# A change to a kernel

A Trainium2 kernel in Tile for eight cores. Each change is traced through the code before it is run; then its result is given, and at the end why.

## The inputs

From the reference program:

~~~python
kernel_name = 'mk_macaron_d1_jaxref_r8_c31123'
_drawn_inputs = setup_float32
def setup_float32(seed: int=0):
    np.random.seed(seed)
    _w = jnp.asarray
    def _L0_attn_setup():
        import jax, jax.numpy as jnp
        import numpy as np
        HIDDEN = 128
        HEADS = 16
        HEAD_DIM = HIDDEN // HEADS
        key = jax.random.key(0)
        ks = jax.random.split(key, 9)
        s = 1.0 / np.sqrt(HIDDEN)
        def lin(kw, kb):
            W = jax.random.uniform(kw, (HIDDEN, HIDDEN), jnp.float32, -s, s)
            b = jax.random.uniform(kb, (HIDDEN,), jnp.float32, -s, s)
            return (W, b)
        Wq, bq = lin(ks[0], ks[1])
        Wk, bk = lin(ks[2], ks[3])
        Wv, bv = lin(ks[4], ks[5])
        Wo, bo = lin(ks[6], ks[7])
        x = jax.random.normal(ks[8], (2, 256, HIDDEN), jnp.float32)
        return {'x': x, 'Wq': Wq, 'bq': bq, 'Wk': Wk, 'bk': bk, 'Wv': Wv, 'bv': bv, 'Wo': Wo, 'bo': bo}
    _L0_attn_in = _L0_attn_setup()
    def _L0_ffn_setup():
        import jax, jax.numpy as jnp
        import numpy as np
        K = 2
        key = jax.random.key(0)
        ks = jax.random.split(key, 7)
        B, S, D, E = (2, 256, 128, 8)
        H = 4 * D
        sd = 1.0 / np.sqrt(D)
        sh = 1.0 / np.sqrt(H)
        return {'x': jax.random.normal(ks[0], (B, S, D), jnp.float32), 'Wr': jax.random.normal(ks[1], (D, E), jnp.float32) * sd, 'br': jax.random.normal(ks[2], (E,), jnp.float32) * sd, 'W1': jax.random.normal(ks[3], (E, D, H), jnp.float32) * sd, 'b1': jax.random.normal(ks[4], (E, H), jnp.float32) * sd, 'W2': jax.random.normal(ks[5], (E, H, D), jnp.float32) * sh, 'b2': jax.random.normal(ks[6], (E, D), jnp.float32) * sh}
    _L0_ffn_in = _L0_ffn_setup()
    _d = {'L0_attn_x': _L0_attn_in['x'], 'L0_attn_Wq': _L0_attn_in['Wq'], 'L0_attn_bq': _L0_attn_in['bq'], 'L0_attn_Wk': _L0_attn_in['Wk'], 'L0_attn_bk': _L0_attn_in['bk'], 'L0_attn_Wv': _L0_attn_in['Wv'], 'L0_attn_bv': _L0_attn_in['bv'], 'L0_attn_Wo': _L0_attn_in['Wo'], 'L0_attn_bo': _L0_attn_in['bo'], 'L0_ffn_Wr': _L0_ffn_in['Wr'], 'L0_ffn_br': _L0_ffn_in['br'], 'L0_ffn_W1': _L0_ffn_in['W1'], 'L0_ffn_b1': _L0_ffn_in['b1'], 'L0_ffn_W2': _L0_ffn_in['W2'], 'L0_ffn_b2': _L0_ffn_in['b2']}
    _x0 = _d['L0_attn_x']
    _d['L0_attn_x'] = jax.random.normal(jax.random.fold_in(jax.random.key(0), 1), (8, 512, 128), dtype=_x0.dtype)
    del _x0
    return _d
def setup_float32(seed=0):
    import zlib
    import numpy as np
    out = dict(_drawn_inputs(seed))
    spreads = {}
    factors = {'L0_attn_Wq': 2.751, 'L0_attn_bq': 8.0, 'L0_attn_Wk': 2.67, 'L0_attn_bk': 8.0}
    for name, (base, spread) in spreads.items():
        noise = np.random.default_rng([zlib.crc32(name.encode()), seed]).standard_normal(out[name].shape)
        drawn = base * np.exp(spread * noise) if base else spread * noise
        out[name] = jnp.asarray(drawn.astype(out[name].dtype))
    for name, factor in factors.items():
        out[name] = (out[name] * factor).astype(out[name].dtype)
    return out
def setup_inputs():
    return {k: jnp.asarray(v).astype(jnp.bfloat16) for k, v in setup_float32(0).items()}
~~~

## The kernel

This version passes the check below. Lines that stand in the diff are not repeated here, as marked.

~~~python
import numpy as np
from concourse import mybir, bass
F32 = mybir.dt.float32
BF = mybir.dt.bfloat16
I32 = mybir.dt.int32
ACTF = mybir.ActivationFunctionType
OP = mybir.AluOpType
AX = mybir.AxisListType
ET = mybir.EngineType
P = 128
E = 8
S = 512
SCALE = float(1.0 / np.sqrt(8))
BOUND = 60.0
def input_shard_spec():
    return {"L0_attn_x": (("core_a", "core_b", "hbm"), None, None)}
def run(first, *others):
    while True:
        for _ in range(first[1]):
            try:
                next(first[0])
            except StopIteration:
                return
        for gen, n in others:
            for _ in range(n):
                next(gen, None)
def kernel(tc, ins, outs):
# ... lines 28 to 40 stand in the diff
        xs = bp.tile([P, 4, P], BF, name="xs")
        nc.sync.dma_start(out=xs[:], in_=g("attn_x")[0].rearrange("(p c) d -> p c d", c=4))
        ident = cp.tile([P, P], BF, name="ident")
        identf = cp.tile([P, P], F32, name="identf")
        warm = cp.tile([P, 512], BF, name="warm")
        b1p = cp.tile([P, 512], BF, name="b1p")
# ... lines 47 to 59 stand in the diff
        wr = cp.tile([P, E], BF, name="wr")
        brb = cp.tile([P, E], BF, name="brb")
        w1 = bp.tile([P, E, 512], BF, name="w1")
        w2 = bp.tile([P, E, 4, P], BF, name="w2")
        w1v = g("ffn_W1").rearrange("e d h -> d e h")
        w2v = g("ffn_W2").rearrange("e (p c) d -> p e c d", c=4)
        nc.scalar.dma_start(out=b1p[0:8], in_=g("ffn_b1")[:, :])
        nc.scalar.dma_start(out=wr[:], in_=g("ffn_Wr")[:, :])
        nc.scalar.dma_start(out=brb[:], in_=g("ffn_br")[:].partition_broadcast(P))
        for i in range(4):
            nc.sync.dma_start(out=w1[:, 2 * i:2 * i + 2], in_=w1v[:, 2 * i:2 * i + 2])
        for i in range(4):
            nc.sync.dma_start(out=w2[:, 2 * i:2 * i + 2], in_=w2v[:, 2 * i:2 * i + 2])
            if i == 0:
                nc.sync.dma_start(out=b2p[0:8], in_=g("ffn_b2")[:, :])
        wqkvo = bp.tile([P, 4, P], BF, name="wqkvo")
        bvb = cp.tile([P, P], BF, name="bvb")
        bob = cp.tile([P, P], BF, name="bob")
        for i, n in enumerate(["Wq", "Wk", "Wv", "Wo"]):
            nc.sync.dma_start(out=wqkvo[:, i], in_=g("attn_" + n)[:, :])
        nc.sync.dma_start(out=brow[0:1], in_=g("attn_bq")[:].rearrange("(o p) -> o p", o=1))
        nc.sync.dma_start(out=brow[1:2], in_=g("attn_bk")[:].rearrange("(o p) -> o p", o=1))
        nc.sync.dma_start(out=bvb[:], in_=g("attn_bv")[:].partition_broadcast(P))
        nc.sync.dma_start(out=bob[:], in_=g("attn_bo")[:].partition_broadcast(P))
# ... lines 84 to 95 stand in the diff
        x1b = bp.tile([P, 4, P], F32, name="x1b")
        x2 = bp.tile([P, 4, P], F32, name="x2")
        kT = bp.tile([P, S], BF, name="kT")
        qc = bp.tile([P, S], BF, name="qc")
        qT = bp.tile([P, 4, S], BF, name="qT")
        fin = bp.tile([P, 4, P], BF, name="fin")
        wrc = cp.tile([P, E], F32, name="wrc")
        bT = cp.tile([P, 2], F32, name="bT")
        wT = bp.tile([P, 4, P], BF, name="wT")
        w1c = bp.tile([P, E, 512], BF, name="w1c")
        mx = cp.tile([P, 4], F32, name="mx")
        flag = cp.tile([P, 1], I32, name="flag")
        def prep_w1(e):
            pc = ps("up", (P, 512), F32, "pc")
# ... lines 110 to 119 stand in the diff
            for c in range(n):
# ... lines 121 to 136 stand in the diff
            if plus:
                nc.vector.tensor_scalar(xT[:], pt[:], plus, None, OP.add)
# ... lines 139 to 152 stand in the diff
            sc = wp.tile(bc, F32, name=f"sc{n}")
            m8 = wp.tile([P, n, 8], F32, name=f"m8{n}")
            ex = wp.tile(bc, F32, name=f"ex{n}")
            pe = wp.tile(bc, F32, name=f"pe{n}")
            sm = wp.tile([P, n], F32, name=f"sm{n}")
            for c in range(n):
                nc.vector.scalar_tensor_tensor(sc[:, c], pr[:, c], rs[:, c:c + 1], brb[:], OP.mult, OP.add)
# ... lines 160 to 188 stand in the diff
                        nc.tensor.matmul(pb[:, i], sel[:, e0 + i], wgT[:], start=True, stop=True)
                    i = 0
                    while i < m:
                        k = i
                        while k < m and ((e0 + k) in act) == ((e0 + i) in act):
                            k += 1
                        d = wb[:, e0 + i:e0 + k]
                        if (e0 + i) in act:
                            nc.vector.tensor_tensor(d, pb[:, i:k], xo[:].unsqueeze(1).to_broadcast([P, k - i, N]), OP.mult)
                        else:
                            nc.scalar.copy(d, pb[:, i:k])
                        i = k
                    yield
            def up(e):
                hts[e] = hT = wp.tile([P, 4, N], BF, name=f"hT{n}", bufs=4)
                rhs = wb[:, e] if e in act else xo[:]
                for k0 in range(0, 4, kk):
                    ph = ps(phtag, (P, kk, N), F32, "ph")
                    for k in range(kk):
                        nc.tensor.matmul(ph[:, k], w1c[:, e, (k0 + k) * P:(k0 + k + 1) * P], rhs, start=True, stop=True)
                    d = hT[:, k0:k0 + kk]
                    if e in act or e in late:
                        nc.scalar.activation(d, ph[:], ACTF.Relu)
                    else:
                        nc.vector.scalar_tensor_tensor(d, ph[:], 0.0, wb[:, e].unsqueeze(1).to_broadcast([P, kk, N]),
                                                       OP.max, OP.mult)
                    yield
            def down(e):
                if "acc" not in box:
                    box["acc"] = ps("acc", (P, n, P), F32)
                    for c in range(n):
                        nc.tensor.matmul(box["acc"][:, c], wgT[:, c * P:(c + 1) * P], b2p[:], start=(c == 0), stop=False,
                                         skip_group_check=True)
                acc = box["acc"]
                for k in range(4):
                    for c in range(n):
                        nc.tensor.matmul(acc[:, c], hts[e][:, k, c * P:(c + 1) * P], w2[:, e, k],
                                         start=False, stop=(k == 3 and e == E - 1), skip_group_check=True)
            if not late:
                yield from weights()
            for e in range(E):
                yield from up(e)
                if late and e == late[-1]:
                    yield from weights()
                    for l in late:
                        nc.vector.tensor_tensor(hts[l][:], hts[l][:], wb[:, l].unsqueeze(1).to_broadcast([P, 4, N]), OP.mult)
                        if l != e:
                            down(l)
                elif e and e - 1 not in late[:-1]:
                    down(e - 1)
                    yield
# ... lines 240 to 252 stand in the diff
        def qkv(h):
            cs = slice(2 * h, 2 * h + 2)
            ts = slice(h * 256, (h + 1) * 256)
            src = x1[:, cs]
            rs, mv = ln_stats(src, 2)
            nc.gpsimd.tensor_tensor(x1b[:, cs], src, bob[:].unsqueeze(1).to_broadcast([P, 2, P]), OP.add)
# ... lines 259 to 273 stand in the diff
                                    bvb[:].rearrange("p (h d) -> p h d", d=8).unsqueeze(1).to_broadcast([P, 2, 16, 8]), OP.add)
            sq = wp.tile([P, 2, 256], BF, name="sq")
# ... lines 276 to 284 stand in the diff
            nc.vector.tensor_tensor(m2[:], mx[:, 0:2], mx[:, 2:4], OP.max)
# ... lines 286 to 292 stand in the diff
            def __init__(self, c0, n):
# ... lines 294 to 310 stand in the diff
                    self.po = ps("po", (P, self.n, 16, 9), F32)
                for gi in range(4):
                    for jj, j in enumerate(js):
                        h = 4 * gi + j
                        for c in range(self.n):
                            nc.tensor.matmul(self.po[:, c, h], pT[:, gi, jj, c * P:(c + 1) * P], vaug[:, kc, h],
                                             start=self.first, stop=(kc == 3), skip_group_check=True)
                            self.first = False
            def steps(self, kcs, last=False, pairs=False):
                m = 4 // self.n
                for kc in kcs:
                    for j0 in range(0, 4, m):
                        u = self.scores(kc, list(range(j0, j0 + m)), pairs)
                        if self.pend is not None:
                            self.values(*self.pend)
                        self.pend = u
                        yield
                if last:
                    self.values(*self.pend)
                    yield
            def project(self):
                n, po = self.n, self.po
                cs = slice(self.c0, self.c0 + n)
                ri = wp.tile([P, n, 16], F32, name=f"ri{n}")
                nc.vector.reciprocal(ri[:], po[:, :, :, 8])
                on = wp.tile([P, n, P], BF, name=f"on{n}")
# ... lines 337 to 349 stand in the diff
                yield
        def exact_attention():
            with tc.For_i(0, 4, 1) as c:
                with tc.For_i(0, 16, 1) as h:
                    qh = wp.tile([P, P], BF, name="qh")
# ... lines 355 to 361 stand in the diff
                    nc.vector.tensor_scalar(m[:], m[:], -SCALE, None, OP.mult)
# ... lines 363 to 374 stand in the diff
                    nc.vector.tensor_scalar(oslow[:].rearrange("p c d -> p (c d)")[:, bass.ds(c * P + h * 8, 8)], po[:],
                                            rsum[:], None, OP.mult)
        A, B = {}, {}
        maskj = cp.tile([P, 4], F32, name="maskj")
# ... lines 379 to 406 stand in the diff
                                        axis=AX.XY, op=OP.add)
# ... lines 408 to 418 stand in the diff
                yield
            rp = rest_of_prologue()
# ... lines 421 to 427 stand in the diff
            a0, a1, a2 = Attn(0, 2), Attn(2, 1), Attn(3, 1)
            run((qkv(0), 1), (fB, 2))
# ... lines 430 to 436 stand in the diff
            drain(a0s)
            check()
            run((a0.steps([2], False, True), 1))
            val = nc.values_load(flag[0:1, 0:1], engines=[ET.PE, ET.Activation, ET.DVE, ET.Pool, ET.SP], min_val=0, max_val=1)
            with tc.If(val != 0):
                exact_attention()
# ... lines 443 to 467 stand in the diff
            def down(e):
# ... lines 469 to 474 stand in the diff
                hT = wp.tile([P, 4, P], BF, name="hTl", bufs=8)
                hts.append(hT)
                if e % 2:
                    nc.vector.tensor_scalar(hT[:], ph[:], 0.0, None, OP.max)
                else:
# ... lines 480 to 499 stand in the diff
            with tc.collective(replica_groups=[list(range(8))], shared_outs=[recv[:]], sems=1) as cc:
                (rsem,) = cc.sems
                cc.remote_dma_broadcast_einops(recv[:], fin[:, lo:hi], remote_sem=rsem, repeat="R p c d -> S p R c d")
                cc.wait_inc(rsem, 16, acquire=[recv[:]])
            nc.sync.dma_start(out=ov[:, :, lo:hi], in_=recv[:])
~~~

## The check

Each version is built for the chip and then run in the instruction-level simulator with its race detector on. The run must end, and the outputs must be finite and agree with the reference within bounds. A version can fail by a data race, a semaphore race, a deadlock, NaN or inf, wrong values, a read of memory that it has not written, or a refusal by the build. The simulator fills memory that was never written with NaN and refuses most reads of bytes that still belong to an earlier tile. Tile gives a tile its slot at its first write; tiles of one tag take their slots in the order in which the code first writes them, while other ready work may be reordered; a deadlock over slots is found when the kernel is built.

## Change 1, to the kernel above

~~~diff
--- before.py
+++ after.py
@@ -28,13 +28,13 @@
     nc = tc.nc
     out = outs[0]
     g = lambda n: ins["L0_" + n]
-    nc.scalar.preload_act_table_set("natural_log_exp_and_others")
+    nc.scalar.preload_act_table_set("exp_and_others")
     with (
         tc.sbuf_pool(name="const", bufs=1) as cp,
         tc.sbuf_pool(name="big", bufs=1) as bp,
         tc.sbuf_pool(name="work", bufs=2) as wp,
     ):
-        BANKS = {"S": 1, "up": 4, "ph": 2, "acc": 1, "po": 1, "y": 1}
+        BANKS = {"S": 2, "up": 4, "ph": 2, "ch": 2, "acc": 1, "po": 1, "y": 1}
         phase = {}
         def ps(tag, shape, dt=F32, name=None):
             return phase["pool"].tile(list(shape), dt, name=name or tag, tag=tag, bufs=BANKS[tag])
@@ -47,13 +47,15 @@
         b2p = cp.tile([P, P], BF, name="b2p")
         brow = cp.tile([P, P], BF, name="brow")
         onesb = cp.tile([P, P], BF, name="onesb")
-        eps = cp.tile([P, 1], F32, name="eps")
+        ebase = cp.tile([P, 1], F32, name="ebase")
+        mhalf = cp.tile([P, 1], F32, name="mhalf")
         nc.vector.memset(ident[:], 1.0)
+        nc.vector.memset(b1p[:], 0.0)
         nc.vector.memset(warm[:], 0.0)
         nc.gpsimd.affine_select(out=ident[:], in_=ident[:], pattern=[[-1, P]], compare_op=OP.is_equal,
                                 fill=0.0, base=0, channel_multiplier=1)
-        nc.vector.memset(b1p[:], 0.0)
-        nc.vector.memset(eps[:], 1e-5)
+        nc.vector.memset(ebase[:], float(np.e))
+        nc.vector.memset(mhalf[:], -0.5)
         nc.vector.memset(b2p[:], 0.0)
         nc.vector.memset(brow[:], 0.0)
         nc.vector.memset(onesb[:], 1.0)
@@ -84,12 +86,8 @@
         sel = cp.tile([P, E, P], BF, name="sel")
         nc.gpsimd.tensor_copy(sel[:], ident[:, 0:E].unsqueeze(2).to_broadcast([P, E, P]))
         cent = cp.tile([P, P], BF, name="cent")
-        nc.vector.tensor_scalar(cent[:], ident[:], -1.0 / P, None, OP.add)
         b1s = cp.tile([P, 512], BF, name="b1s")
-        nc.vector.tensor_scalar(b1s[:], b1p[:], 1.0 / P, None, OP.mult)
         wgp = cp.tile([P, 8, P], BF, name="wgp")
-        nc.gpsimd.memset(wgp[:, 0:4], 0.0)
-        nc.gpsimd.tensor_copy(identf[:], ident[:])
         vaug = bp.tile([P, 4, 16, 9], BF, name="vaug")
         oslow = bp.tile([P, 4, P], BF, name="oslow")
         x1 = bp.tile([P, 4, P], F32, name="x1")
@@ -110,10 +108,7 @@
             nc.tensor.matmul(pc[:], sel[:, e], b1s[:], start=True, stop=False)
             nc.tensor.matmul(pc[:], cent[:], w1[:, e], start=False, stop=True)
             d, s_ = w1c[:, e].rearrange("p (c i) -> p c i", c=4), pc[:].rearrange("p (i c) -> p c i", c=4)
-            if e in (1, 3, 4, 5):
-                nc.vector.tensor_copy(d, s_)
-            else:
-                nc.scalar.copy(d, s_)
+            nc.scalar.copy(d, s_)
         def ln_stats(src, n):
             st = wp.tile([P, n, 6], F32, name=f"st{n}")
             mv = wp.tile([P, n, 2], F32, name=f"mv{n}")
@@ -121,16 +116,16 @@
                 nc.vector.bn_stats(st[:, c], src[:, c])
             for c in range(n):
                 nc.vector.bn_aggr(mv[:, c], st[:, c])
-            lv = wp.tile([P, n], F32, name=f"lv{n}")
-            nc.scalar.activation(lv[:], mv[:, :, 1], ACTF.Ln, bias=eps[:])
+            ve = wp.tile([P, n], F32, name=f"ve{n}")
+            nc.gpsimd.tensor_scalar(ve[:], mv[:, :, 1], 1e-5, None, OP.add)
             rs = wp.tile([P, n], F32, name=f"rs{n}")
-            nc.scalar.activation(rs[:], lv[:], ACTF.Exp, scale=-0.5)
+            nc.gpsimd.tensor_tensor(rs[:], ve[:], mhalf[:].to_broadcast([P, n]), OP.pow)
             return rs, mv
         def normalized_T(src, n, rs, mv, plus, name):
             xn = wp.tile([P, n, P], BF, name=f"xn{n}")
             for c in range(n):
                 nc.vector.tensor_scalar(xn[:, c], src[:, c], mv[:, c, 0:1], rs[:, c:c + 1], OP.subtract, OP.mult)
-            pt = ps("ph", (P, n * P), BF, "pt")
+            pt = ps("ch", (P, n * P), BF, "pt")
             for c in range(n):
                 nc.tensor.transpose(pt[:, c * P:(c + 1) * P], xn[:, c], ident[:])
             xT = wp.tile([P, n * P], BF, name=name + str(n))
@@ -139,14 +134,18 @@
             else:
                 nc.vector.tensor_copy(xT[:], pt[:])
             return xT
-        def router(src, n, c0, rs, f32, res):
-            pt = ps("ph", (P, n * P), F32 if f32 else BF, "ptr")
+        def router_in(src, n, f32):
+            pt = ps("ch", (P, n * P), F32 if f32 else BF, "ptr")
             for c in range(n):
                 nc.tensor.transpose(pt[:, c * P:(c + 1) * P], src[:, c], (identf if f32 else ident)[:])
             xT = wp.tile([P, n * P], F32, name=f"xT{n}{f32}")
-            nc.scalar.copy(xT[:], pt[:])
-            yield
-            pr = ps("ph", (P, n, E), F32, "pr")
+            if f32:
+                nc.vector.tensor_copy(xT[:], pt[:])
+            else:
+                nc.scalar.copy(xT[:], pt[:])
+            return xT
+        def router(xT, n, c0, rs, f32, res, direct):
+            pr = ps("ch", (P, n, E), F32, "pr")
             for c in range(n):
                 nc.tensor.matmul(pr[:, c], xT[:, c * P:(c + 1) * P], wrc[:], start=True, stop=True)
             bc = [P, n, E]
@@ -160,29 +159,34 @@
             for c in range(n):
                 nc.vector.max(m8[:, c], sc[:, c])
             nc.vector.tensor_tensor(ex[:], sc[:], m8[:, :, 0:1].to_broadcast(bc), OP.subtract)
-            nc.scalar.activation(ex[:], ex[:], ACTF.Exp)
+            nc.gpsimd.tensor_tensor(ex[:], ebase[:].unsqueeze(2).to_broadcast(bc), ex[:], OP.pow)
             nc.vector.tensor_tensor(pe[:], sc[:], m8[:, :, 1:2].to_broadcast(bc), OP.is_ge)
             nc.vector.tensor_tensor(pe[:], pe[:], ex[:], OP.mult)
             nc.vector.tensor_reduce(out=sm[:], in_=pe[:], axis=AX.X, op=OP.add)
             nc.vector.reciprocal(sm[:], sm[:])
-            res["w"] = w = wp.tile(bc, F32, name=f"w{n}{f32}")
-            nc.vector.scalar_tensor_tensor(w[:], pe[:], 0.5, sm[:].unsqueeze(2).to_broadcast(bc), OP.mult, OP.mult)
             wg = wgp[:, (4 if f32 else 0) + c0:(4 if f32 else 0) + c0 + n]
-            nc.gpsimd.tensor_copy(wg[:, :, 0:E], w[:])
-            yield
-            pw = ps("ph", (P, n * P), BF, "pw")
+            if direct:
+                w = wg[:, :, 0:E]
+            else:
+                res["w"] = w = wp.tile(bc, F32, name=f"w{n}{f32}")
+            nc.vector.scalar_tensor_tensor(w if direct else w[:], pe[:], 0.5, sm[:].unsqueeze(2).to_broadcast(bc), OP.mult, OP.mult)
+            if not direct:
+                nc.gpsimd.tensor_copy(wg[:, :, 0:E], w[:])
+            yield
+            pw = ps("ch", (P, n * P), BF, "pw")
             for c in range(n):
                 nc.tensor.transpose(pw[:, c * P:(c + 1) * P], wg[:, c], ident[:])
-            nc.scalar.copy(res["wgT"][:], pw[:])
+            nc.vector.tensor_copy(res["wgT"][:], pw[:])
             yield
         def ffn(xo, wgT, n, src, dst, act, phtag="ph", late=(), pbtag="ph"):
             N = n * P
-            kk = 512 // N
+            width = {"up": 512, "ph": 256}
+            kk = width[phtag] // N
             hts = {}
             wb = wp.tile([P, E, N], BF, name=f"wb{n}")
             box = {}
             def weights():
-                m = 512 // N
+                m = width[pbtag] // N
                 for e0 in range(0, E, m):
                     pb = ps(pbtag, (P, m, N), F32, "pb")
                     for i in range(m):
@@ -240,13 +244,15 @@
             down(E - 1)
             nc.vector.tensor_tensor(dst, box["acc"][:], src, OP.add)
             yield
-        def head(src, n, c0, f32, res):
+        def head(src, n, c0, f32, res, direct=True):
+            res["wgT"] = wp.tile([P, n * P], BF, name=f"wgT{n}{f32}")
+            xT = router_in(src, n, f32)
+            yield
             rs, mv = ln_stats(src, n)
             yield
             res["xo"] = normalized_T(src, n, rs, mv, 1.0, f"xo{f32}")
             yield
-            res["wgT"] = wp.tile([P, n * P], BF, name=f"wgT{n}{f32}")
-            yield from router(src, n, c0, rs, f32, res)
+            yield from router(xT, n, c0, rs, f32, res, direct)
         def drain(gen):
             for _ in gen:
                 pass
@@ -259,15 +265,16 @@
             yield
             anT = normalized_T(src, 2, rs, mv, 0.0, "anT")
             yield
-            pq = ps("ph", (P, 2, 256), F32, "pq")
-            nc.tensor.matmul(pq[:, 0], wT[:, 0], anT[:], start=True, stop=True)
-            nc.tensor.matmul(pq[:, 1], wT[:, 1], anT[:], start=True, stop=True)
-            nc.scalar.activation(qc[:, ts], pq[:, 0], ACTF.Identity, bias=bT[:, 0:1])
-            nc.vector.tensor_scalar(kT[:, ts], pq[:, 1], bT[:, 1:2], None, OP.add)
+            pq = ps("ch", (P, 256), F32, "pq")
+            nc.tensor.matmul(pq[:], wT[:, 0], anT[:], start=True, stop=True)
+            pk = ps("ch", (P, 256), F32, "pk")
+            nc.tensor.matmul(pk[:], wT[:, 1], anT[:], start=True, stop=True)
+            nc.scalar.activation(qc[:, ts], pq[:], ACTF.Identity, bias=bT[:, 0:1])
+            nc.vector.tensor_scalar(kT[:, ts], pk[:], bT[:, 1:2], None, OP.add)
             for j in range(4):
                 nc.vector.tensor_scalar(qT[:, j, ts], qc[:, ts], maskj[:, j:j + 1], None, OP.mult)
             yield
-            pv = ps("ph", (P, 2, P), F32, "pv")
+            pv = ps("ch", (P, 2, P), F32, "pv")
             for c in range(2):
                 nc.tensor.matmul(pv[:, c], anT[:, c * P:(c + 1) * P], wT[:, 2], start=True, stop=True)
             nc.vector.tensor_tensor(vaug[:, cs, :, 0:8], pv[:].rearrange("p c (h d) -> p c h d", d=8),
@@ -276,9 +283,10 @@
             nc.gpsimd.tensor_tensor(sq[:, 0], qc[:, ts], qc[:, ts], OP.mult)
             nc.gpsimd.tensor_tensor(sq[:, 1], kT[:, ts], kT[:, ts], OP.mult)
             yield
-            pn = ps("ph", (P, 2, 256), F32, "pn")
-            nc.tensor.matmul(pn[:], hblk[:].rearrange("p h d -> p (h d)"), sq[:], start=True, stop=True)
-            nc.vector.tensor_reduce(out=mx[:, 2 * h:2 * h + 2], in_=pn[:], axis=AX.X, op=OP.max)
+            for i in range(2):
+                pn = ps("ch", (P, 256), F32, "pn")
+                nc.tensor.matmul(pn[:], hblk[:].rearrange("p h d -> p (h d)"), sq[:, i], start=True, stop=True)
+                nc.vector.tensor_reduce(out=mx[:, 2 * h + i:2 * h + i + 1], in_=pn[:], axis=AX.X, op=OP.max)
             yield
         def check():
             m2 = wp.tile([P, 2], F32, name="m2")
@@ -286,7 +294,7 @@
             okb = wp.tile([P, 1], BF, name="okb")
             nc.vector.tensor_tensor(m2[:, 0:1], m2[:, 0:1], m2[:, 1:2], OP.mult)
             nc.vector.tensor_scalar(okb[:], m2[:, 0:1], BOUND * BOUND * 8.0, None, OP.is_le)
-            pf = ps("ph", (P, 1), F32, "pf")
+            pf = ps("ch", (P, 1), F32, "pf")
             nc.tensor.matmul(pf[:], onesb[:], okb[:], start=True, stop=True)
             nc.vector.tensor_scalar(flag[:], pf[:], 127.5, None, OP.is_lt)
         class Attn:
@@ -294,17 +302,17 @@
                 self.c0, self.n, self.po, self.pend, self.first = c0, n, None, None, True
             def scores(self, kc, js, pairs):
                 n = self.n
-                sp = ps("S", (P, 4, len(js), n * P), F32, "sp")
-                for grp in ((1, 0), (3, 2)) if pairs else ((3, 0, 1, 2),):
+                sps = [ps("S", (P, 2, len(js), n * P), F32, "sp") for _ in range(2)]
+                for grp in ((0, 1), (2, 3)) if pairs else ((3, 2, 1, 0),):
                     with tc.manual_schedule(engines={ET.PE}):
                         for jj, j in enumerate(js):
                             for gi in grp:
-                                nc.tensor.matmul(sp[:, gi, jj], kT[32 * gi:32 * gi + 32, kc * P:(kc + 1) * P],
+                                nc.tensor.matmul(sps[gi // 2][:, gi % 2, jj], kT[32 * gi:32 * gi + 32, kc * P:(kc + 1) * P],
                                                  qT[32 * gi:32 * gi + 32, j, self.c0 * P:(self.c0 + n) * P],
                                                  start=True, stop=True)
                 pT = wp.tile([P, 4, len(js), n * P], BF, name=f"pT{n}", bufs=4)
-                for gi in range(4):
-                    nc.scalar.activation(pT[:, gi], sp[:, gi], ACTF.Exp, scale=SCALE)
+                for i in range(2):
+                    nc.scalar.activation(pT[:, 2 * i:2 * i + 2], sps[i][:], ACTF.Exp, scale=SCALE)
                 return kc, js, pT
             def values(self, kc, js, pT):
                 if self.po is None:
@@ -337,13 +345,13 @@
                 nc.vector.tensor_tensor(on[:].rearrange("p c (h d) -> p c h d", d=8), po[:, :, :, 0:8],
                                         ri[:].unsqueeze(3).to_broadcast([P, n, 16, 8]), OP.mult)
                 nc.vector.copy_predicated(on[:], flag[:].unsqueeze(2).to_broadcast([P, n, P]), oslow[:, cs])
-                pt = ps("ph", (P, n * P), BF, "pto")
+                pt = ps("ch", (P, n * P), BF, "pto")
                 for c in range(n):
                     nc.tensor.transpose(pt[:, c * P:(c + 1) * P], on[:, c], ident[:])
                 oT = wp.tile([P, n * P], BF, name=f"oT{n}")
                 nc.vector.tensor_copy(oT[:], pt[:])
                 yield
-                pa = ps("ph", (P, n, P), F32, "pa")
+                pa = ps("ch", (P, n, P), F32, "pa")
                 for c in range(n):
                     nc.tensor.matmul(pa[:, c], oT[:, c * P:(c + 1) * P], wT[:, 3], start=True, stop=True)
                 nc.vector.tensor_tensor(x2[:, cs], pa[:], x1b[:, cs], OP.add)
@@ -355,7 +363,7 @@
                     nc.vector.tensor_scalar(qh[:], qc[:, bass.ds(c * P, P)], hsel[:, bass.ds(h, 1)], None, OP.mult)
                     vh = wp.tile([P, 4, 8], BF, name="vh")
                     nc.vector.tensor_copy(vh[:], vaug[:, :, bass.ds(h, 1), 0:8].rearrange("p k o d -> p k (o d)"))
-                    sp = ps("ph", (P, S), F32, "sps")
+                    sp = ps("S", (P, S), F32, "sps")
                     nc.tensor.matmul(sp[:], qh[:], kT[:], start=True, stop=True)
                     m = wp.tile([P, 1], F32, name="m")
                     nc.vector.tensor_reduce(out=m[:], in_=sp[:], axis=AX.X, op=OP.max)
@@ -363,12 +371,12 @@
                     pr = wp.tile([P, S], BF, name="prs")
                     rsum = wp.tile([P, 1], F32, name="rsum")
                     nc.scalar.activation(pr[:], sp[:], ACTF.Exp, scale=SCALE, bias=m[:], accum_out=rsum[:])
-                    pt = ps("ph", (P, S), BF, "pts")
+                    pt = ps("ch", (P, S), BF, "pts")
                     for kc in range(4):
                         nc.tensor.transpose(pt[:, kc * P:(kc + 1) * P], pr[:, kc * P:(kc + 1) * P], ident[:])
                     pT = wp.tile([P, S], BF, name="pTs")
                     nc.vector.tensor_copy(pT[:], pt[:])
-                    po = ps("ph", (P, 8), F32, "pos")
+                    po = ps("ch", (P, 8), F32, "pos")
                     for kc in range(4):
                         nc.tensor.matmul(po[:], pT[:, kc * P:(kc + 1) * P], vh[:, kc], start=(kc == 0), stop=(kc == 3))
                     nc.vector.reciprocal(rsum[:], rsum[:])
@@ -379,28 +387,41 @@
         hsel = cp.tile([P, 16], F32, name="hsel")
         hblk = cp.tile([P, 16, 8], BF, name="hblk")
         with tc.psum_pool(name="ps1", bufs=1, reuse_waits="tile") as phase["pool"]:
-            pwarm = ps("acc", (P, 512), F32, "pwarm")
-            for _ in range(9):
-                nc.tensor.matmul(pwarm[:], warm[:, :P], warm[:], start=True, stop=True)
             hA, hB = head(xs[:, 0:2], 2, 0, False, A), head(xs[:, 2:4], 2, 2, False, B)
-            next(hA)
-            pcw = ps("po", (P, E), F32, "pcw")
-            nc.tensor.matmul(pcw[:], onesb[:], wr[:], start=True, stop=True)
-            nc.vector.scalar_tensor_tensor(wrc[:], pcw[:], -1.0 / P, wr[:], OP.mult, OP.add)
-            prep_w1(0)
-            prep_w1(1)
-            next(hA)
-            drain(hA)
-            prep_w1(2)
-            prep_w1(3)
-            fA = ffn(A["xo"], A["wgT"], 2, xs[:, 0:2], x1[:, 0:2], (3, 5, 7), "up", (0, 1), "up")
-            for _ in range(4):
+            with tc.manual_schedule(engines={ET.PE, ET.Activation, ET.DVE}):
+                pwarm = ps("acc", (P, 512), F32, "pwarm")
+                for _ in range(6):
+                    nc.tensor.matmul(pwarm[:], warm[:, :P], warm[:], start=True, stop=True)
+                nc.vector.tensor_scalar(cent[:], ident[:], -1.0 / P, None, OP.add)
+                next(hA)
+                next(hA)
+                nc.gpsimd.memset(wgp[:, 0:4], 0.0)
+                nc.vector.tensor_scalar(b1s[:], b1p[:], 1.0 / P, None, OP.mult)
+                prep_w1(0)
+                next(hA)
+                pcw = ps("po", (P, E), F32, "pcw")
+                nc.tensor.matmul(pcw[:], onesb[:], wr[:], start=True, stop=True)
+                nc.vector.scalar_tensor_tensor(wrc[:], pcw[:], -1.0 / P, wr[:], OP.mult, OP.add)
+                prep_w1(1)
+                fA = ffn(A["xo"], A["wgT"], 2, xs[:, 0:2], x1[:, 0:2], (4, 6, 7), "up", (0, 1, 2), "up")
                 next(fA)
+                next(fA)
+                next(hA)
+                prep_w1(2)
+                next(fA)
+                next(fA)
+                next(hA)
+                prep_w1(3)
+                next(fA)
+            next(hB)
+            next(hB)
+            next(hB)
             def rest_of_prologue():
                 for e in range(4, 8):
                     prep_w1(e)
                     yield
                 nc.gpsimd.memset(wgp[:, 4:8], 0.0)
+                nc.gpsimd.tensor_copy(identf[:], ident[:])
                 nc.gpsimd.memset(vaug[:], 1.0)
                 nc.gpsimd.memset(oslow[:], 0.0)
                 nc.vector.tensor_reduce(out=maskj[:], in_=ident[:].rearrange("p (g j d) -> p j g d", g=4, j=4),
@@ -408,11 +429,11 @@
                 nc.vector.tensor_reduce(out=hsel[:], in_=ident[:].rearrange("p (h d) -> p h d", d=8), axis=AX.X, op=OP.add)
                 nc.gpsimd.tensor_copy(hblk[:], hsel[:].unsqueeze(2).to_broadcast([P, 16, 8]))
                 yield
-                pb1 = ps("ph", (P, P), BF, "pb1")
+                pb1 = ps("ch", (P, P), BF, "pb1")
                 nc.tensor.transpose(pb1[:], brow[:], ident[:])
                 nc.vector.tensor_copy(bT[:], pb1[:, 0:2])
                 yield
-                ptw = ps("ph", (P, 512), BF, "ptw")
+                ptw = ps("ch", (P, 512), BF, "ptw")
                 for i in range(4):
                     nc.tensor.transpose(ptw[:, i * P:(i + 1) * P], wqkvo[:, i], ident[:])
                 nc.scalar.copy(wT[:].rearrange("p i o -> p (i o)"), ptw[:])
@@ -421,7 +442,7 @@
             run((fA, 1), (rp, 1), (hB, 1))
             drain(rp)
             drain(hB)
-            fB = ffn(B["xo"], B["wgT"], 2, xs[:, 2:4], x1[:, 2:4], (2, 5))
+            fB = ffn(B["xo"], B["wgT"], 2, xs[:, 2:4], x1[:, 2:4], (1, 3, 5), pbtag="up")
             for _ in range(4):
                 next(fB)
         with tc.psum_pool(name="ps2", bufs=1, reuse_waits="tile") as phase["pool"]:
@@ -430,7 +451,7 @@
             a0s = a0.steps([0, 1])
             for _ in range(2):
                 next(a0s)
-                for _ in range(5):
+                for _ in range(7):
                     next(fB, None)
             drain(fB)
             run((qkv(1), 1), (a0s, 1))
@@ -443,25 +464,29 @@
             run((a0.steps([3], True, True), 1))
             C, D, F = {}, {}, {}
             a1s, a2s = a1.steps([0, 1, 2, 3], True), a2.steps([0, 1, 2, 3], True)
-            def chain(a, c0, n, res):
+            def chain(a, c0, n, res, direct=True):
                 yield from a.project()
-                yield from head(x2[:, c0:c0 + n], n, c0, True, res)
-            def second(c0, n, res, act):
-                yield from ffn(res["xo"], res["wgT"], n, x2[:, c0:c0 + n], fin[:, c0:c0 + n], act)
-            ch0, ch1, ch2 = chain(a0, 0, 2, C), chain(a1, 2, 1, D), chain(a2, 3, 1, F)
+                yield from head(x2[:, c0:c0 + n], n, c0, True, res, direct)
+            def second(c0, n, res, act, phtag="ph"):
+                yield from ffn(res["xo"], res["wgT"], n, x2[:, c0:c0 + n], fin[:, c0:c0 + n], act, phtag)
+            ch0, ch1, ch2 = chain(a0, 0, 2, C), chain(a1, 2, 1, D), chain(a2, 3, 1, F, False)
             def filler():
                 yield from ch0
                 yield from second(0, 2, C, (3, 6))
-                yield from ch1
-                yield from second(2, 1, D, (1, 4, 6))
             fill = filler()
-            run((a1s, 1), (fill, 3))
-            run((a2s, 1), (ch1, 1), (fill, 3))
-            for _ in range(4):
+            run((a1s, 1), (fill, 4))
+            run((a2s, 1), (ch1, 2), (fill, 6))
+            for _ in range(5):
                 next(ch2)
+                next(ch1, None)
                 next(fill, None)
                 next(fill, None)
+            drain(ch1)
             drain(fill)
+            drain(ch2)
+            fC = second(2, 1, D, (1, 3, 5, 7), "up")
+            for _ in range(4):
+                next(fC)
         with tc.psum_pool(name="ps3", bufs=1, reuse_waits="tile") as phase["pool"]:
             y = ps("y", (P, E, P), F32)
             hts = []
@@ -469,6 +494,8 @@
                 for k in range(4):
                     nc.tensor.matmul(y[:, e], hts[e][:, k], w2[:, e, k], start=(k == 0), stop=(k == 3))
             for e in range(E):
+                next(fC, None)
+                next(fC, None)
                 ph = ps("up", (P, 4, P), F32, "phl")
                 for k in range(4):
                     nc.tensor.matmul(ph[:, k], w1c[:, e, k * P:(k + 1) * P], F["xo"][:], start=True, stop=True)
@@ -480,20 +507,21 @@
                     nc.scalar.activation(hT[:], ph[:], ACTF.Relu)
                 if e:
                     down(e - 1)
+            drain(fC)
             down(E - 1)
-            drain(ch2)
-            pb = ps("ph", (P, P), F32, "pbl")
+            pb = ps("ch", (P, P), F32, "pbl")
             nc.tensor.matmul(pb[:], F["wgT"][:], b2p[:], start=True, stop=True)
             prev = x2[:, 3]
             for e in range(E):
-                acc = wp.tile([P, P], F32, name="accl")
-                nc.vector.scalar_tensor_tensor(acc[:] if e < E - 1 else fin[:, 3], y[:, e], F["w"][:, 0, e:e + 1], prev,
-                                               OP.mult, OP.add)
-                prev = acc[:]
+                dst = fin[:, 3]
+                if e < E - 1:
+                    dst = wp.tile([P, P], F32, name="accl")[:]
+                nc.vector.scalar_tensor_tensor(dst, y[:, e], F["w"][:, 0, e:e + 1], prev, OP.mult, OP.add)
+                prev = dst
                 if e == E - 2:
-                    acc = wp.tile([P, P], F32, name="accl")
-                    nc.vector.tensor_tensor(acc[:], pb[:], prev, OP.add)
-                    prev = acc[:]
+                    dst = wp.tile([P, P], F32, name="accl")[:]
+                    nc.vector.tensor_tensor(dst, pb[:], prev, OP.add)
+                    prev = dst
         ov = out[:, :, :].rearrange("r (p c) d -> p r c d", c=4)
         for h, (lo, hi) in enumerate(((0, 3), (3, 4))):
             recv = bp.tile([P, E, hi - lo, P], BF, name=f"recv{h}")
~~~

### Trace

1. Hunks in order.
- ACT set becomes `exp_and_others`; `BANKS` gives S 2 and adds ch 2.
- `eps` leaves; `ebase` and `mhalf` come; the memsets, `cent`, `b1s`, `wgp` and `identf` writes move.
- `prep_w1` copies on ACT only; `ln_stats` and the router's exponential use `OP.pow` on gpsimd.
- `router` is split into `router_in` and `router`, with `direct` writes into `wgp`.
- `ffn` takes a width per tag; `qkv` splits `pq` and `pn`; `scores` uses two S tiles.
- The prologue runs under `manual_schedule`; chain 1 leaves `filler`; `fC` crosses from ps2 into ps3; the tail names `dst`.

2. New constants. `ebase` and `mhalf` are memset in full before any generator runs. `mhalf[:].to_broadcast([P, n])` and `ebase[:].unsqueeze(2).to_broadcast(bc)` give [P,n] and [P,n,E], matching `ve` and `ex`. All operands of the gpsimd instructions are SBUF tiles (`mv`, `ve`, `rs`, `ex`), so the rule against GpSimd on PSUM is kept. Base mv+1e-5 is positive, and e to a non-positive power is finite; no NaN arises. No printed line still names `eps` or uses Ln, and Exp, Relu, Copy and Identity remain. The Trainium skill describes `exp_and_others` as anchored on exp, with cheap functions present in every set.

3. Moved writes: who writes before the first read? `cent` is written before `next(hA)`, `b1s` before `prep_w1(0)`. `wgp[:, 0:4]` is zeroed after hA's second step; hA's first write to it is in step 4. `wrc` is written after step 3 and read in step 4. `identf` is now copied in `rest_of_prologue`, drained inside ps1; its only readers are f32 heads in ps2. `wgp[:, 4:8]` is zeroed there too. Each closes.

4. `direct`. For A, B, C, D, `w = wg[:, :, 0:E]` is the bf16 output of the final multiply, with no accumulation. The only reader of `res["w"]` is `F["w"]`, and ch2 passes `False`, so the key exists. The index regions are 0:2, 2:4, 4:6, 6:7, 7:8, all disjoint.

5. hA and fA by hand. `head` yields five times: transpose, stats, xo, weights, wgT. `fA` is built after step 3, where `A["xo"]` exists; `A["wgT"]` is assigned at the first step. kk = 512//256 = 2, so `up` takes two steps: two for e=0, two for e=1 (w1c 0 and 1 ready), then `prep_w1(2)` stands before the pair for e=1 and before e=2's first half. hA's fifth step has copied wgT before `weights()` begins. In `run`, e=2 finishes, four weight steps pass, and each trip also prepares one of w1c 4 to 7, so e=4 finds its weights.

6. `late` = (0,1,2): three hT tiles live in 4 slots. At e=2 weights come, then three multiplies, with down(0) and down(1) between them. At e=3, e-1=2 is not in `late[:-1]`, so down(2) runs. At e=1 the skip holds. Every expert is added once; stop falls at e=7.

7. fB: pbtag "up", m=2, four weight steps, exactly the four `next(fB)` in ps1. Its `ph` tiles therefore begin in ps2. fC: n=1, weights on ph with m = 256//128 = 2, four steps in ps2; its `up` and `acc` tiles begin in ps3. No tile straddles a pool.

8. PSUM sums. ps1: acc 1, po 1, up 4, ch 2 tiles of at most 1024 B (`ptw` is 512 bf16, f32 widths are 256): eight banks even at one bank per tile. ps2: an S tile is 2·2·256·4 = 4096 B, two of them four banks; ch 2 and ph 2 tiles of at most 1024 B; acc 1024 B; po 2·16·9·4 = 1152 B. At one bank per tile that is 4+2+2+1+1 = 10, over eight. By bytes it is 8192+2048+2048+1024+1152 = 14464 of 16384; with half-bank tiles paired, 4+1+1+1+1 = 8. ps3: y 4096 B is two, up four, acc one, ch two tiles of 512 B: nine or eight by the same choice. Does this pool, opened with `psum_pool(..., bufs=1, reuse_waits="tile")`, pad each small tile to a bank? General padding to a bank is the described behaviour of the tile pool, which makes refusal a real risk. The splitting of `pq`, `pn` and the `width` of 256 fit only a pool that packs. No printed line settles the padding.

9. If two ch tiles share a bank, does `start=True` damage a neighbour? The Trainium skill's PSUM page says the flag clears bits for the bank, not data. ch and ph results are single start/stop matmuls or transposes, except `pos`, whose four matmuls have no other ch write in the loop trip before them pending. Apart from `pos`, no open sum sits in ch or ph; po and acc, like `pc` and `y`, carry open sums. Within packed pairs, ACT reading `pq` and DVE reading `pk` would be a bank collision unless ordered; PSUM bank order is the scheduler's work, and whether it covers two tiles here is not printed.

10. S tiles. For n=2, each gi owns 2·256·4 = 2048 B, one bank; for n=1, 4·128·4 = 2048 B again. So concurrent row groups 0 to 3 write four different banks; the row-tile collision does not occur. In the order (3,2,1,0), `sps[1]` is first written, then `sps[0]`; both slots are freed by Exp reads, which follow that call's matmuls. The next call waits on those, with no cycle. Exp writes `pT[:, 2i:2i+2]`, covering gi 0 to 3.

11. po has one slot. a1's first `values` falls in its second step, after fill's first step ran a0's `project`, which reads po before its first yield. a2 against ch1 is the same: ch1 steps twice after a2's first step. No slot cycle.

12. Chain counts. ch has 2+5 yields; five bare `next(ch2)` are safe, and `drain(ch2)` finishes it before `F["xo"]` is read in ps3. ch1 gets 2 per a2s step, 10 offered, and `drain(ch1)` follows, before D is read. n=1 work tiles have two users with two slots.

13. Manual schedule in the prologue. PE, ACT and DVE follow code order, and every consumer there is written after its producer; the gpsimd steps between read only earlier results. With up 4 and ch 2, each tile's reader precedes the write that needs its slot. No deadlock.

14. Tail. `dst` for e<7 is a fresh accl tile; e=6 is followed by the b2 addition, e=7 writes `fin[:, 3]`. Both prior and new accl fit two slots. `fC` is drained before fin is sent, so chunk 2 is complete; its acc is ordered by data.

15. Weighing. Data flow, counts and slots all close. The one place open is PSUM space in ps2 and ps3: with padding the build would refuse; with packing ps2 comes to eight banks exactly. The deliberate halving of `pq`, `pn` and the ph `width` leans to packing. The riskiest new access is the reading of `pq` and `pk`; no printed line closes it outright. The forecast is a pass, with the refusal as the main alternative.

Verdict before the run: it passes the check (chance of passing: 62 in 100).

### Result

The version was refused by the build.

~~~text
ValueError: Not enough space for pool "ps2" with 20 kb per partition, max_allocated=0 in MemoryType.PSUM. There was 8 banks left
Pool allocated at kernel.py:498
~~~

## Trying a fix

Step 8 found this fault: the 20 kb that `ps2` asks for are its ten padded banks, against the 8 left. Its nine for `ps3` would be refused next. One `ph` slot, and one `ch` slot after `ps1`, bring both to eight, keeping the split `S` tiles and tags.

~~~diff
--- before.py
+++ after.py
@@ -35,5 +35,5 @@
         tc.sbuf_pool(name="work", bufs=2) as wp,
     ):
-        BANKS = {"S": 2, "up": 4, "ph": 2, "ch": 2, "acc": 1, "po": 1, "y": 1}
+        BANKS = {"S": 2, "up": 4, "ph": 1, "ch": 2, "acc": 1, "po": 1, "y": 1}
         phase = {}
         def ps(tag, shape, dt=F32, name=None):
@@ -268,7 +268,7 @@
             pq = ps("ch", (P, 256), F32, "pq")
             nc.tensor.matmul(pq[:], wT[:, 0], anT[:], start=True, stop=True)
+            nc.scalar.activation(qc[:, ts], pq[:], ACTF.Identity, bias=bT[:, 0:1])
             pk = ps("ch", (P, 256), F32, "pk")
             nc.tensor.matmul(pk[:], wT[:, 1], anT[:], start=True, stop=True)
-            nc.scalar.activation(qc[:, ts], pq[:], ACTF.Identity, bias=bT[:, 0:1])
             nc.vector.tensor_scalar(kT[:, ts], pk[:], bT[:, 1:2], None, OP.add)
             for j in range(4):
@@ -446,4 +446,5 @@
             for _ in range(4):
                 next(fB)
+        BANKS["ch"] = 1
         with tc.psum_pool(name="ps2", bufs=1, reuse_waits="tile") as phase["pool"]:
             a0, a1, a2 = Attn(0, 2), Attn(2, 1), Attn(3, 1)
~~~

With padding, `ps1` holds acc 1, po 1, up 4, ch 2; `ps2` holds S 4, ch 1, ph 1, acc 1, po 1; `ps3` holds y 2, up 4, acc 1, ch 1: eight banks each. The new risk is a slot deadlock. Every printed `ch` or `ph` tile is read before the next of its tag is written, now also `pq` before `pk`, so none is expected. A fault hidden until now in the prologue or the gpsimd powers remains possible. Chance of passing: 77 in 100.

The patched version passed the check.

The run confirms that one `ch` and one `ph` slot fit `ps2`, and one `ch` slot `ps3`, and that the build finds no slot deadlock; the patched version was not run on a chip. The patch cures the fault. It gives up the overlap that a second `ch` slot would have allowed after `ps1`, and a second `ph` slot in `ps2`. Moving the `pk` lines behind the `pq` read was not tested alone, so its need is not proven.

## Why change 1 failed

The deciding rule is that each slot of a tag costs whole 2 KiB banks, however small its tile; the language's description of the tile pool gives it, and the message's total bears it out. Before the change the same count made eight in `ps2`: one S slot of 8192 B (four banks), `ph` 2, `acc` 1 and `po` 1.

On a chip. The build refuses this version, so no program exists and nothing reaches a chip.

The trace in hindsight. Step 8 went wrong. It formed the right sum, "4+2+2+1+1 = 10, over eight", and then set it aside with "No printed line settles the padding"; step 15 assumed packing from the halved shapes. Step 8's line that the splitting of `pq`, `pn` and the `width` of 256 "fit only a pool that packs" is false too: the patched version keeps all three with padded tiles and passes. The kernel before the change points the other way. Counted by whole banks, each of its pools came to exactly eight: `ps1` with up 4, ph 2, acc 1 and po 1; `ps2` with S 4, ph 2, acc 1 and po 1; `ps3` with y 2, up 4 and ph 2. Yet its `acc` and `po` tiles in `ps2` were only 1024 and 1152 B.

Step 8 also saw that `ps3` could come to nine banks: y 2, up 4, acc 1, ch 2. By the same rule that would be a second refusal (not run); with `ch` at one slot it is eight in the patched version.

Step 9's question about `pq` and `pk` sharing a bank does not arise: padded tiles never share one, and in the patched version they take the same slot in turn.

To carry over. When a change adds a PSUM tag or slot, total each pool in whole banks per slot, however small the tiles are: a 1024 B tile costs 2048 B. To put two in a bank, the code itself must split one tile.
